# A change to a kernel

A Trainium2 kernel in raw Bass. Each change is traced through the code before it is run; then its result is given, and at the end why.

## The inputs

The reference program's inputs, by name, type and shape:

~~~text
L0_attn_x: float32 [4, 1024, 256]
L0_attn_w_attn: float32 [768, 256]
L0_attn_w_proj: float32 [256, 256]
L0_ffn_gate_w: float32 [8, 256]
L0_ffn_gate_b: float32 [8]
L0_ffn_expert_bias: float32 [8]
L0_ffn_w1: float32 [8, 256, 1024]
L0_ffn_b1: float32 [8, 1024]
L0_ffn_w2: float32 [8, 1024, 256]
L0_ffn_b2: float32 [8, 256]
~~~

## The kernel

This version passes the check below. Parts that the changes do not touch are left out, as marked.

~~~python
from contextlib import ExitStack
import concourse.bass as bass
from concourse import mybir
F32 = mybir.dt.float32
F16 = mybir.dt.float16
BF16 = mybir.dt.bfloat16
I32 = mybir.dt.int32
ALU = mybir.AluOpType
ACT = mybir.ActivationFunctionType
X_AX = mybir.AxisListType.X
B, T, D = 4, 1024, 256
NT = B * T
NC = NT // 128
CPB = T // 128
H = 16
E = 8
F = 1024
NS = NT // 128 + E - 1
XSH = 10
R = 8
LAG = 12
# ... lines 22 to 29 stand in the diff
    def up(self):
        self.n += 1
        return self.sem
def on(c):
    return 0 <= c < NC
def n_inter(c):
# ... lines 36 to 42 stand in the diff
            return ctx.enter_context(nc.sbuf_tensor(name, shape, dt))
        def sem(name):
            return ctx.enter_context(nc.semaphore(name))
        PS = [ctx.enter_context(nc.psum_tensor(f"ps{i}", [128, 512], F32)) for i in range(8)]
        W = sb("W", [128, E * 8192], F16)
        ST = sb("ST", [128, 4096], F32)
        CT = sb("CT", [128, C_N], F32)
        XR = [sb(f"XR{i}", [128, 512], F32) for i in range(R)]
# ... lines 51 to 58 stand in the diff
        nv = sb("nv", [128, 4], F32)
        nr = sb("nr", [128, 2], F32)
        DN = sb("DN", [128, 16], F32)
        tri16 = sb("tri16", [128, 128], BF16)
        one16 = sb("one16", [128, 128], BF16)
        id16 = sb("id16", [128, 128], F16)
        B1 = sb("B1", [128, E, 8], F32)
        B1S = sb("B1S", [128, E * 8], F32)
# ... lines 67 to 75 left out
        SC = sb("SC", [128, E, 2], I32)
# ... lines 77 to 84 left out
        def cc(a, n, p=128):
            return CT[0:p, a:a + n]
        def sv(i):
            return SV[:, i:i + 1].bitcast(F32)
        QK = [ar(512 * i, 512) for i in range(2)]
        QM = [ar(2048 + 512 * i, 512).rearrange("p (g o n) -> p g o n", g=2, o=2) for i in range(2)]
# ... lines 91 to 94 left out
        YT2 = ar(6400, 256)
# ... lines 96 to 99 left out
        X16 = [t[:, 0:256].bitcast(F16) for t in XR]
# ... lines 101 to 104 left out
        TRI = ar(3328, 128)
        ID32 = cc(C_ID, 128)
# ... lines 107 to 141 stand in the diff
        B2 = ar(2048, 2048)
        OUT = [ar(4096 + i * 256, 256) for i in range(3)]
        RB = [ar(4864 + i * 256, 256) for i in range(3)]
        es, es8, ids = (ar(6656 + i * NS, NS, I32) for i in range(3))
        XT16 = [ar(6144 + i * 256, 256, F16) for i in range(2)]
        H32 = [ST[:, i * 512:(i + 1) * 512] for i in range(2)]
        HH = [ST[:, 2048 + i * 256:2304 + i * 256].bitcast(F16) for i in range(4)]
# ... lines 149 to 154 stand in the diff
            return ap.rearrange("p (c o) -> p c o", o=1).broadcast_to((128, ap.shape[1], n))
        def bm(ap, n):
            return ap.rearrange("p (o c) -> p o c", o=1).broadcast_to((128, n, ap.shape[1]))
        def quarter(n):
            return (w1, w2)[n % 8 // 4][n // 8][:, n % 4 * 512:n % 4 * 512 + 512]
# ... lines 160 to 162 left out
        def weights(n):
# ... lines 164 to 166 left out
                o = ex * 8192 + q * 512
                return src, W[:, o:o + 512], W[:, o + 2048:o + 2560]
# ... lines 169 to 174 stand in the diff
                tile[0:1, s:s + n], engines=(engine,), min_val=0, max_val=(E - 1) * unit,
                skip_runtime_bounds_check_because="a slot's expert is a sum of E - 1 comparisons, each 0 or 1")
# ... lines 177 to 184 stand in the diff
        d_sca = [sem(f"d_sca{i}") for i in range(3)]
        p_ones, p_id, p_one16, p_tri, p_v32 = (sem(n) for n in ("p_ones", "p_id", "p_one16", "p_tri", "p_v32"))
        t_bmx, v_bmd, t_bma, v_eb1 = (sem(n) for n in ("t_bmx", "v_bmd", "t_bma", "v_eb1"))
        v_sq, t_sq, v_sv, a_wa, v_wa, v_bm = (sem(n) for n in ("v_sq", "t_sq", "v_sv", "a_wa", "v_wa", "v_bm"))
        names = ("sums", "na", "nn", "nb", "xh", "xl", "xt", "xTc", "qk", "relu", "exp", "phi", "km", "sc", "pv", "ktr", "kt",
                 "vg", "vh", "lg", "in", "st", "t32", "y1", "yt1", "y", "yt2", "y2", "pr", "res")
        S = {n: sem(f"s_{n}") for n in names}
# ... lines 192 to 199 stand in the diff
        def sync(e):
            def load_x(c):
                if c >= R:
                    e.wait_ge(d_scr[c % R], 16 * (c // R))
                e.dma_start(XR[c % R][:, 256:512], xr[c * 128:(c + 1) * 128, :]).then_inc(d_x[c % R], 16)
            def load_max(n):
                if n >= 4:
                    e.wait_ge(v_wmx, n - 3)
# ... lines 208 to 212 left out
            e.dma_start(WF, wall).then_inc(d_wall, 16)
            load_x(0)
            e.dma_start(CT[:, :], cst).then_inc(d_cst, 16)
            load_x(1)
            e.dma_start(TRI, tri).then_inc(d_tri, 16)
            e.dma_start(GBE[:, 0, :], gb).then_inc(d_small, 16)
            e.dma_start(GBE[:, 1, :], eb).then_inc(d_small, 16)
            e.dma_start(B1[:, :, :], b1).then_inc(d_small, 16)
            for n in range(4):
                load_max(n)
# ... lines 223 to 228 stand in the diff
                load_split(n)
            for p in range(NC + 5):
                c = p - 5
                if on(c):
                    e.wait_ge(S["res"], c + 1)
                    e.dma_start(scr[c * 128:(c + 1) * 128, :], XR[c % R][:, :]).then_inc(d_scr[c % R], 16)
                for n in (2 * p + 2, 2 * p + 3):
                    if 4 <= n < NW:
                        load_max(n)
                for n in (2 * p - 8, 2 * p - 7):
                    if 4 <= n < NW:
# ... lines 240 to 248 stand in the diff
            e.wait_ge(v_sq, 1)
            for n0, n1, bank in ((0, 512, 3), (512, 776, 4)):
# ... lines 251 to 253 left out
            def xt(c):
                e.wait_ge(S["xl"], c + 1)
                if c == 0:
                    e.wait_ge(p_id, 1)
                if c >= 1:
                    e.wait_ge(S["phi"], c)
# ... lines 260 to 264 left out
            def qk(c):
# ... lines 266 to 268 left out
                if c >= 1:
                    e.wait_ge(S["kt"], c)
                for j in range(4):
                    n = 0
                    for k in range(2):
                        for xl_, wl in ((0, 0), (1, 0), (0, 1)):
                            n += 1
                            a = e.matmul(PS[0][:, j * 128:(j + 1) * 128], WA[:, wl, k, j * 128:(j + 1) * 128],
                                         x_part(c, xl_, k), start=(n == 1), stop=(n == 6))
                a.then_inc(S["qk"], 1)
            def vg(c):
                if c >= 1:
                    e.wait_ge(S["lg"], c)
# ... lines 282 to 287 stand in the diff
                        n += 1
                        a = e.matmul(PS[1][:, 0:264], x_part(c, xl_, k), WA[:, wl, k, 512:776],
                                     start=(n == 1), stop=(n == 6))
                a.then_inc(S["vg"], 1)
            def ktr(c):
                e.wait_ge(S["phi"], c + 1)
                for g in range(2):
                    a = e.transpose(PS[0][:, g * 128:(g + 1) * 128], QK[c % 2][:, 256 + g * 128:384 + g * 128], ID32)
                a.then_inc(S["ktr"], 1)
            def scores(c):
                e.wait_ge(S["km"], c + 1)
# ... lines 299 to 306 left out
                for g in range(2):
                    for r in range(4):
                        rows = slice(32 * r, 32 * r + 32)
                        a = e.matmul(PSC[r][:, g * 256:(g + 1) * 256], QK[c % 2][rows, 256 + g * 128:384 + g * 128],
                                     QM[c % 2][rows, g], start=True, stop=True)
                a.then_inc(S["sc"], 1)
# ... lines 313 to 340 left out
            def st(c):
                if c % CPB == CPB - 1:
                    return
                e.wait_ge(S["kt"], c + 1)
                e.wait_ge(S["vh"], c + 1)
# ... lines 346 to 352 left out
            def yt1(c):
# ... lines 354 to 356 left out
                e.wait_ge(s_[0], min(c + 2, NC))
# ... lines 358 to 367 left out
            def pr(c):
                e.wait_ge(S["y2"], c + 1)
                if c == 0:
                    e.wait_ge(d_wp, 16)
                for k in range(2):
# ... lines 373 to 385 stand in the diff
                ex = p // 4 - 1
                e.wait_ge(v_mx, ex + 1)
                e.wait_ge(S["vh"], min(p - 1, NC))
                e.wait_ge(S["lg"], min(p - 1, NC))
                e.transpose(PMX, MX[:, ex, :], ID32).then_inc(t_mx, 1)
            def mxa(p):
# ... lines 392 to 395 left out
                if ex == 0:
                    e.wait_ge(p_one16, 1)
                e.matmul(PMA, ON2, MMD[:, ex, :], start=True, stop=True).then_inc(t_mxa, 1)
            for p in range(NC + 5):
                if on(p - 3):
                    scores(p - 3)
                    st(p - 3)
                if on(p - 2):
                    ktr(p - 2)
# ... lines 405 to 410 stand in the diff
                if on(p - 4):
                    yt1(p - 4)
                if on(p - 3):
                    inter(p - 3)
                mxa(p)
                if on(p - 1):
                    qk(p - 1)
                if on(p - 4):
                    yt2(p - 4)
                if on(p - 1):
                    vg(p - 1)
                if on(p - 4):
# ... lines 423 to 439 stand in the diff
                    e.wait_ge(a_tx, s)
                x16 = XG[s % NG][:, 0:256].bitcast(F16)
# ... lines 442 to 448 left out
            def g1(s, f):
                h = 2 * s + f // 4
                dst = PS[h % 4][:, (f % 4) * 128:(f % 4 + 1) * 128]
# ... lines 452 to 492 left out
        def vector(e):
# ... lines 494 to 518 left out
            e.tensor_reduce(nv[:, 1:2], PS[4][:, 0:264], X_AX, ALU.max).then_inc(dv.up(), 1)
# ... lines 520 to 522 left out
            e.tensor_scalar(ni[:, 0:1], nv[:, 2:3].bitcast(I32), 23, None, ALU.logical_shift_right).then_inc(dv.up(), 1)
# ... lines 524 to 526 left out
            e.tensor_scalar(ni[:, 0:1], ni[:, 0:1], 1.0, None, ALU.add).then_inc(dv.up(), 1)
            e.wait_ge(dv.sem, dv.n)
            e.tensor_scalar(ni[:, 0:1], ni[:, 0:1], 1, None, ALU.logical_shift_right).then_inc(dv.up(), 1)
            e.wait_ge(dv.sem, dv.n)
            e.tensor_scalar(SI[:, 0:1], ni[:, 0:1], -1.0, 205.0, ALU.mult, ALU.add)
            e.tensor_scalar(SI[:, 1:2], ni[:, 0:1], 39.0, None, ALU.add).then_inc(dv.up(), 1)
# ... lines 533 to 536 left out
            e.scalar_tensor_tensor(WA[:, 1, :, :], WF, sv(0), WA[:, 0, :, :], ALU.mult, ALU.subtract).then_inc(v_wa, 1)
            e.wait_ge(d_small, 48)
            e.tensor_reduce(BM[:, :], B1[:, :, :], X_AX, ALU.max, apply_absolute_value=True).then_inc(v_bm, 1)
            def largest_b1():
                e.wait_ge(t_bmx, 1)
                e.tensor_reduce(BMD[:, 8:9], PBX, X_AX, ALU.max).then_inc(dv.up(), 1)
                e.wait_ge(dv.sem, dv.n)
                e.tensor_scalar(BMD[:, 0:8], cc(C_ID, 8, 8), BMD[:, 8:9], None, ALU.mult).then_inc(v_bmd, 1)
            def exponent_b1():
# ... lines 546 to 548 left out
                e.tensor_scalar(EB[:, :].bitcast(I32), EB[:, :].bitcast(I32), EXP, None,
                                ALU.bitwise_and).then_inc(dv.up(), 1)
                e.wait_ge(dv.sem, dv.n)
# ... lines 552 to 557 stand in the diff
            def s_mask(c, r):
                e.wait_ge(S["sc"], c + 1)
                if c >= 1:
                    e.wait_ge(S["pv"], c)
                e.tensor_tensor(S32[r].rearrange("p (b n) -> p b n", b=4),
                                PSC[r][:, :].rearrange("p (b n) -> p b n", b=4), msk, ALU.mult).then_inc(s_[r], 1)
            def t32(c):
# ... lines 565 to 569 left out
                e.tensor_tensor(T32[:, :, :, 0:17], PS[6][:, 0:272].rearrange("p (g h e) -> p g h e", g=2, h=8),
                                mh, ALU.mult).then_inc(S["t32"], 1)
            def y(c):
# ... lines 573 to 575 left out
                e.tensor_scalar(d, o[:, :, 16:17], 1e-6, None, ALU.add).then_inc(dv.up(), 1)
# ... lines 577 to 581 left out
                e.tensor_tensor(Y32.rearrange("p (h e) -> p h e", h=16), o[:, :, 0:16],
                                d.broadcast_to((128, 16, 16)), ALU.mult).then_inc(S["y"], 1)
            def res(c):
                xb = XR[c % R]
                e.wait_ge(S["pr"], c + 1)
                e.tensor_tensor(xb[:, 256:512], PS[2][:, 256:512], xb[:, 256:512], ALU.add).then_inc(S["res"], 1)
            def w_max(n):
# ... lines 589 to 594 left out
                if n % 8 == 7:
                    e.wait_ge(v_wmx, n + 1)
                    e.tensor_reduce(MX[:, ex, :], MX8[:, :, :], X_AX, ALU.max).then_inc(v_mx, 1)
            def largest(p):
# ... lines 599 to 602 left out
                e.tensor_reduce(m, PMX, X_AX, ALU.max).then_inc(dv.up(), 1)
                e.wait_ge(dv.sem, dv.n)
                e.tensor_scalar(MMD[:, p // 4 - 1, :], cc(C_ID, 2, 2), m, None, ALU.mult).then_inc(v_mm, 1)
            def scale(p):
                if p % 4 or not 1 <= p // 4 <= E:
                    return
                ex = p // 4 - 1
                m = PMA
                e.wait_ge(t_mxa, ex + 1)
                e.tensor_scalar(m, PMA, 2.0 ** -47, 2.0 ** 113, ALU.max, ALU.min).then_inc(v_sc, 1)
                e.wait_ge(v_sc, 3 * ex + 1)
                e.tensor_scalar(m.bitcast(I32), m.bitcast(I32), EXP, None, ALU.bitwise_and).then_inc(v_sc, 1)
                e.wait_ge(v_sc, 3 * ex + 2)
                e.tensor_scalar(SC[:, ex, :], m.bitcast(I32), -1.0, 268.0 * 2 ** 23,
                                ALU.mult, ALU.add).then_inc(v_sc, 1)
            def scales_ffn():
                m, u = EM[:, :, :].bitcast(I32), float(1 << 23)
                e.wait_ge(v_sc, 3 * E)
                e.tensor_scalar(m, SC[:, :, :], -1.0, 268 * u, ALU.mult, ALU.add).then_inc(dv.up(), 1)
                e.wait_ge(dv.sem, dv.n)
                e.scalar_tensor_tensor(EH[:, :], m[:, :, 0], 9 * u, EB[:, :].bitcast(I32),
                                       ALU.add, ALU.max).then_inc(dv.up(), 1)
                e.wait_ge(dv.sem, dv.n)
                e.tensor_scalar(SB[:, :], EH[:, :], -1.0, 268 * u, ALU.mult, ALU.add)
                e.scalar_tensor_tensor(TAs[:, :, 0], m[:, :, 0], 117 * u, EH[:, :], ALU.add, ALU.subtract)
                e.scalar_tensor_tensor(TAs[:, :, 1], m[:, :, 1], -155 * u, EH[:, :], ALU.add,
                                       ALU.add).then_inc(dv.up(), 1)
                e.wait_ge(dv.sem, dv.n)
                e.tensor_scalar(TAs[:, :, :], TAs[:, :, :], u, 254 * u, ALU.max, ALU.min)
# ... lines 632 to 720 stand in the diff
                    sums(p + 2)
                if on(p - 4):
                    res(p - 4)
# ... lines 724 to 754 stand in the diff
                if s % NR == 0:
                    at.update(experts(mybir.EngineType.DVE, es, 1, s))
            def bias(s, q):
# ... lines 758 to 764 left out
                e.scalar_tensor_tensor(H32[h % 2].rearrange("p (f n) -> p f n", f=4),
                                       PS[h % 4][:, :].rearrange("p (f n) -> p f n", f=4),
                                       TAs[:, :, 0][:, bass.ds(at[s], 1)].bitcast(F32), b,
                                       ALU.mult, ALU.add).then_inc(v_h, 1)
            def low(h):
# ... lines 770 to 775 left out
                e.scalar_tensor_tensor(HL2[h % 4], H32[h % 2], 0.0, HH[h % 4], ALU.max, ALU.subtract).then_inc(v_hl, 1)
            def rest(s):
                if s == 0:
                    e.wait_ge(d_b2, 16)
# ... lines 780 to 782 left out
                e.tensor_tensor(RB[s % 3], XG[s % NG][:, 256:512], B2[:, bass.ds(at[s] * 256, 256)],
                                ALU.add).then_inc(v_rb, 1)
# ... lines 785 to 795 left out
            for s in range(NS + 2):
                if s < NS:
                    if s == 0:
                        e.wait_ge(v_es, 1)
# ... lines 800 to 808 left out
        def scalar(e):
            e.wait_ge(v_sv, 1)
            e.activation(WA[:, 0, :, :], WF, ACT.Copy, scale=sv(0)).then_inc(a_wa, 1)
            def xh(c):
                e.wait_ge(S["nb"], c + 1)
                e.activation(X16[c % R][:, 0:256], XN, ACT.Copy).then_inc(S["xh"], 1)
            def xTc(c):
# ... lines 816 to 818 left out
                e.activation(xT[c % 2][:, :], PX, ACT.Copy).then_inc(S["xTc"], 1)
            def relu(c):
                e.wait_ge(S["qk"], c + 1)
                if c >= 2:
                    e.wait_ge(S["sc"], c - 1)
                if n_inter(c - 2) > 0:
                    e.wait_ge(S["in"], n_inter(c - 2))
                e.activation(QK[c % 2], PS[0][:, :], ACT.Relu, scale=sv(1)).then_inc(S["relu"], 1)
            def exp(c):
                e.wait_ge(S["relu"], c + 1)
                e.activation(PS[0][:, :], PS[0][:, :], ACT.Exp, scale=sv(1)).then_inc(S["exp"], 1)
            def kt(c):
                e.wait_ge(S["ktr"], c + 1)
                e.wait_ge(S["xt"], min(c + 2, NC))
# ... lines 833 to 838 stand in the diff
                    e.wait_ge(p_v32, 1)
                if c >= 2:
                    e.wait_ge(S["pv"], c - 1)
# ... lines 842 to 848 stand in the diff
                    e.wait_ge(S["yt1"], c)
                e.activation(YT1, PS[5][:, :], ACT.Copy).then_inc(S["y1"], 1)
            def y2(c):
# ... lines 852 to 857 stand in the diff
                    return
                src, hi_, _ = weights(n)
                e.wait_ge(a_wsc, n + 1)
                e.activation(hi_, src, ACT.Copy).then_inc(a_whi, 1)
            def w_scale(n):
                if not 0 <= n < NW:
# ... lines 864 to 867 left out
                e.activation(src, src, ACT.Copy,
                             scale=SC[:, n // 8, n % 8 // 4:n % 8 // 4 + 1].bitcast(F32)).then_inc(a_wsc, 1)
            for p in range(NC + 5):
                if on(p - 4):
                    y1(p - 4)
                if on(p - 2):
                    vh(p - 2)
                    lg(p - 2)
                w_scale(2 * (p - 5))
                if on(p - 2):
# ... lines 878 to 893 stand in the diff
                    e.wait_ge(t_g1, 2 * (s - 2) + 2)
                e.activation(XT16[s % 2], PT, ACT.Copy).then_inc(a_tx, 1)
# ... lines 896 to 904 left out
            for s in range(NS):
                if s + 1 < NS:
                    tx(s + 1)
                high(2 * s)
# ... lines 909 to 914 stand in the diff
                r_ = rsn[:, c // 2 % 2, :, :]
# ... lines 916 to 918 left out
                e.tensor_scalar(r_[:, 1], mv[:, c % 4 - 1:c % 4 + 1, 1], 1e-5, None, ALU.add).then_inc(po.up(), 1)
                e.wait_ge(po.sem, po.n)
                e.tensor_scalar(r_[:, 0].bitcast(I32), r_[:, 1].bitcast(I32), -0.5, float(0x5f3759df),
                                ALU.mult, ALU.add).then_inc(po.up(), 1)
                e.wait_ge(po.sem, po.n)
                for k in range(3):
                    m = 1.0 if k < 2 else float(2 ** XSH)
                    e.tensor_tensor(nr[:, :], r_[:, 0], r_[:, 0], ALU.mult).then_inc(po.up(), 1)
                    e.wait_ge(po.sem, po.n)
                    e.tensor_tensor(nr[:, :], nr[:, :], r_[:, 1], ALU.mult).then_inc(po.up(), 1)
                    e.wait_ge(po.sem, po.n)
                    e.tensor_scalar(nr[:, :], nr[:, :], -0.5 * m, 1.5 * m, ALU.mult, ALU.add).then_inc(po.up(), 1)
                    e.wait_ge(po.sem, po.n)
                    a = e.tensor_tensor(r_[:, 0], r_[:, 0], nr[:, :], ALU.mult)
                    if k < 2:
                        a.then_inc(po.up(), 1)
                        e.wait_ge(po.sem, po.n)
                a.then_inc(S["nn"], 1)
            def xl(c):
# ... lines 938 to 951 stand in the diff
                src, hi, lo_ = weights(n)
                e.wait_ge(a_whi, n + 1)
                e.tensor_tensor(lo_, src, hi, ALU.subtract).then_inc(p_wlo, 1)
            for p in range(NC + 5):
                if on(p) and p % 2 == 0:
                    nn(p + 1)
                if p == 1:
                    for v in V32:
                        e.memset(v[:, :, 16:17], 1.0)
# ... lines 961 to 976 stand in the diff
            e.wait_ge(p_xg0, NG)
            for c in range(NC - R, NC):
                e.wait_ge(d_scr[c % R], 16 * (c // R + 1))
            e.wait_ge(v_ids, 1)
            def gather(s):
# ... lines 982 to 984 left out
                e.indirect_dma_start(XG[s % NG], None, scr, bass.IndirectOffsetOnAxis(ids[:, s:s + 1], 0),
                                     bounds_check=NT - 1, oob_is_err=False).then_inc(d_gat[s % NG], 16)
            def scatter(s):
                e.wait_ge(v_out, s + 1)
                e.indirect_dma_start(outr, bass.IndirectOffsetOnAxis(ids[:, s:s + 1], 0), OUT[s % 3], None,
                                     bounds_check=NT - 1, oob_is_err=False).then_inc(d_sca[s % 3], 16)
# ... lines 991 to 996 left out
            for i in range(3):
                e.wait_ge(d_sca[i], 16 * ((NS - 1 - i) // 3 + 1))
# ... lines 999 to 1004 left out
def kernel(**inputs):
# ... lines 1006 to 1011 left out
    wall = np.concatenate([inputs["L0_attn_w_attn"], inputs[p + "gate_w"]], 0)
    wall = np.ascontiguousarray(wall.T.reshape(2, 128, 776).transpose(1, 0, 2))
    wp = np.ascontiguousarray(np.asarray(inputs["L0_attn_w_proj"]).T.reshape(2, 128, 256).transpose(1, 0, 2))
    gb = np.ascontiguousarray(np.broadcast_to(np.asarray(inputs[p + "gate_b"])[None], (128, E)))
    eb = np.ascontiguousarray(np.broadcast_to(np.asarray(inputs[p + "expert_bias"])[None], (128, E)))
    w1 = np.ascontiguousarray(np.asarray(inputs[p + "w1"]).reshape(E, 2, 128, F).transpose(0, 2, 1, 3)
                              .reshape(E, 128, 2048))
    w2 = np.ascontiguousarray(np.asarray(inputs[p + "w2"]).reshape(E, 8, 128, D).transpose(0, 2, 1, 3)
                              .reshape(E, 128, 2048))
    b1 = np.ascontiguousarray(np.asarray(inputs[p + "b1"]).reshape(E, 8, 128).transpose(2, 0, 1))
    b2 = np.ascontiguousarray(np.broadcast_to(np.asarray(inputs[p + "b2"]).reshape(1, E * D), (128, E * D)))
    i = np.arange(128)
    cst = np.zeros((128, C_N), np.float32)
    cst[:, C_ID:C_ID + 128] = np.eye(128)
    cst[:, C_MASK:C_MASK + 128] = i[None, :] >= i[:, None]
    cst[:, C_ME:C_ME + 2] = (i[:, None] // 16 % 2) == np.arange(2)[None]
    cst[:, C_MH:C_MH + 8] = (i[:, None] // 16) == np.arange(8)[None]
# ... lines 1029 to 1045 stand in the diff
    program(nc, *args)
    r = _run(nc, [arrays], core_ids=[0])
    return r.results[0]["out_0"]
~~~

## The check

Each version is built for the chip and then run in the instruction-level simulator with its race detector on. The run must end, and the outputs must be finite and agree with the reference within bounds. A version can fail by a data race, a semaphore race, a deadlock, NaN or inf, wrong values, a read of memory that it has not written, or a refusal by the build. The simulator fills memory that was never written with NaN and refuses most reads of bytes that still belong to an earlier tile.

## Change 1, to the kernel above

~~~diff
--- before.py
+++ after.py
@@ -22,8 +22,8 @@
 NR = 8
 NW = 8 * E
 EXP = 255 << 23
-C_ID, C_MASK, C_ME, C_MH, C_ONE, C_WT, C_SL, C_T, C_N = (0, 128, 256, 258, 266, 274, 282, 321, 322)
-D_RST, D_P, D_ID, D_N = (0, 264, 392, 424)
+C_ID, C_MASK, C_ME, C_MH, C_ONE, C_WT, C_SL, C_E4, C_TK, C_T, C_N = (0, 128, 256, 258, 266, 274, 282, 321, 329, 361, 362)
+NONE = float(16 * NT)
 class Count:
     def __init__(self, sem):
         self.sem, self.n = sem, 0
@@ -36,7 +36,7 @@
     return c - c // CPB
 def n_state(c):
     return c + 1 - (c + 1) // CPB
-def program(nc, x, wall, wp, gb, eb, w1, b1, w2, b2, cst, cst2, tri, out):
+def program(nc, x, wall, wp, gb, eb, w1, b1, w2, b2, cst, tri, out):
     ctx = ExitStack()
     with ctx:
         def sb(name, shape, dt):
@@ -51,8 +51,15 @@
         xT = [sb(f"xT{i}", [128, 512], F16) for i in range(2)]
         WA = sb("WA", [128, 2, 2, 776], F16)
         AR = sb("AR", [128, 8960], F32)
-        L = sb("L", [128, NC, E], F32)
-        GBE = sb("GBE", [128, 2, E], F32)
+        L = sb("L", [128, 2, 4, E], F32)
+        GBE = sb("GBE", [128, 3, E], F32)
+        O16 = sb("O16", [128, 2, 4, E], BF16)
+        OX = sb("OX", [128, 2, 4, E], BF16)
+        B4 = sb("B4", [1, 4, E], BF16)
+        R1 = sb("R1", [128, 4, E], F32)
+        M1 = sb("M1", [128, 4], F32)
+        M2 = sb("M2", [128, 4], F32)
+        POS = sb("POS", [128, 4], I32)
         st6 = sb("st6", [128, 6], F32)
         mv = sb("mv", [128, 4, 2], F32)
         rsn = sb("rsn", [128, 2, 2, 2], F32)
@@ -107,35 +114,22 @@
         PSC = [PS[i] for i in (2, 3, 4, 7)]
         PMX = PS[1][0:2, 264:392]
         PMA = PS[1][:, 392:394]
+        PRK = PS[1][:, 400:432].rearrange("p (c e) -> p c e", c=4)
+        PTO = PS[1][:, 432:440]
+        PSL = PS[1][:, 0:NS]
         PBX = PS[7][0:8, 0:128]
         PBA = PS[7][:, 128:136]
         PX = PS[0][:, 256:512].bitcast(F16)
         msk = cc(C_MASK, 128).rearrange("p (o n) -> p o n", o=1).broadcast_to((128, 4, 128))
         mh = cc(C_MH, 8).rearrange("p (o h z) -> p o h z", o=1, z=1).broadcast_to((128, 2, 8, 17))
         VA = ST[:, 0:2048]
-        R1 = VA[:, 0:256].rearrange("p (c e) -> p c e", e=E)
-        R2 = VA[:, 256:512].rearrange("p (c e) -> p c e", e=E)
-        O32 = VA[:, 512:768].rearrange("p (c e) -> p c e", e=E)
-        TT = VA[:, 768:1032].rearrange("p (e c) -> p e c", e=E)
-        PI = VA[:, 1032:1296].rearrange("p (e c) -> p e c", e=E)
-        M1 = VA[:, 1296:1328]
-        M2 = VA[:, 1328:1360]
-        SLI = VA[:, 1360:1392].bitcast(I32)
-        PLI = VA[:, 1392:1424].bitcast(I32)
-        POSI = VA[:, 1424:1456].bitcast(I32)
-        NSI = VA[:, 1456:1464].bitcast(I32)
-        NSF = VA[:, 1464:1472]
-        CSF = VA[:, 1472:1480]
-        BAS = VA[:, 1480:1488]
-        O16 = VA[:, 1488:1616].bitcast(BF16)
-        O16C = O16.rearrange("p (c e) -> p c e", e=E)
-        LC = VA[:, 1624:2048]
-        EQS = VA[:, 0:624].bitcast(F16).rearrange("p (c s) -> p c s", c=32)
-        WAF = WA[:, :, :, :].rearrange("p l k n -> p (l k n)")
-        BO = WAF[:, 0:1248].rearrange("p (c s) -> p c s", c=32)
-        GE = WAF[:, 1248:1248 + 14 * NS].bitcast(F32).rearrange("p (s e) -> p s e", e=7)
-        ESF, IDZ, IDP = (WAF[:, o:o + 2 * NS].bitcast(F32) for o in (1800, 1880, 1960))
-        AO = [t[:, :].bitcast(F16).rearrange("p (c n) -> p c n", c=8) for t in XR[0:4]]
+        NSI = VA[:, 0:8].bitcast(I32)
+        NSF, CSF, DOF, GEP = (VA[:, 8 * i:8 * i + 8] for i in range(1, 5))
+        ROW = VA[:, 40:41]
+        ROI = VA[:, 41:42].bitcast(I32)
+        ESF = VA[:, 64:64 + NS]
+        GE = VA[:, 128:128 + 7 * NS].rearrange("p (s e) -> p s e", e=7)
+        TOK = VA[0:NS, 512:640]
         wt = cc(C_WT, 8)
         NG = 4
         XG = [ar(i * 512, 512) for i in range(NG)]
@@ -149,6 +143,7 @@
         HL2 = [ST[:, 3072 + i * 256:3328 + i * 256].bitcast(F16) for i in range(4)]
         PT = PS[6][:, 0:256].bitcast(F16)
         scr = nc.dram_tensor("scr", [NT, 512], F32, kind="Internal").ap()
+        lst = nc.dram_tensor("lst", [E * NT, 1], F32, kind="Internal").ap()
         outr = out.rearrange("b t d -> (b t) d")
         xr = x.rearrange("b t d -> (b t) d")
         def bc(ap, n):
@@ -169,6 +164,9 @@
             o = ex * 8192 + 4096 + q * 1024
             w = W[:, o:o + 1024].rearrange("p (f l n) -> p f l n", f=2, l=2)
             return src.rearrange("p (f n) -> p f n", f=2), w[:, :, 0], w[:, :, 1]
+        def group(p, first):
+            g = (p - first) // 4
+            return g if (p - first) % 4 == 0 and 0 <= g < NC // 4 else None
         def experts(engine, tile, unit, s):
             n = min(NR, NS - s)
             _, v = nc.values_load_multi_w_load_instructions(
@@ -177,8 +175,9 @@
             return {s + i: v[i] for i in range(n)}
         d_x = [sem(f"d_x{i}") for i in range(R)]
         d_scr = [sem(f"d_scr{i}") for i in range(R)]
-        d_wall, d_wp, d_cst, d_tri, d_small, d_cst2, d_b2 = (
-            sem(n) for n in ("d_wall", "d_wp", "d_cst", "d_tri", "d_small", "d_cst2", "d_b2"))
+        d_wall, d_wp, d_cst, d_tri, d_small, d_lst, d_tok, d_b2 = (
+            sem(n) for n in ("d_wall", "d_wp", "d_cst", "d_tri", "d_small", "d_lst", "d_tok", "d_b2"))
+        d_put = [sem(f"d_put{i}") for i in range(4)]
         d_wm = [sem(f"d_wm{i}") for i in range(4)]
         d_ws = [sem(f"d_ws{i}") for i in range(4)]
         d_gat = [sem(f"d_gat{i}") for i in range(NG)]
@@ -192,8 +191,9 @@
         s_ = [sem(f"s_s{i}") for i in range(4)]
         v_wmx, a_wsc, a_whi, p_wlo = (sem(n) for n in ("v_wmx", "a_wsc", "a_whi", "p_wlo"))
         v_mx, t_mx, v_mm, t_mxa, v_sc, v_ffn = (sem(n) for n in ("v_mx", "t_mx", "v_mm", "t_mxa", "v_sc", "v_ffn"))
-        v_o16, t_cnt, v_es, v_bo, v_ao, t_ids, v_ids, p_xg0 = (
-            sem(n) for n in ("v_o16", "t_cnt", "v_es", "v_bo", "v_ao", "t_ids", "v_ids", "p_xg0"))
+        p_none, v_gb, v_o16, p_ox, t_rk, v_pos, p_pos, v_row, t_ids, v_ids, v_es, p_xg0 = (
+            sem(n) for n in ("p_none", "v_gb", "v_o16", "p_ox", "t_rk", "v_pos", "p_pos", "v_row", "t_ids", "v_ids",
+                             "v_es", "p_xg0"))
         v_rb, t_tx, a_tx, v_out, t_g2 = (sem(f"f_{n}") for n in ("rb", "ptx", "tx", "out", "g2"))
         t_g1, v_h, a_hh, v_hl, t_hd = (sem(f"f_{n}") for n in ("g1", "h", "hh", "hl", "hd"))
         dv, po = Count(sem("dv")), Count(sem("po"))
@@ -223,6 +223,8 @@
             for c in range(2, 4):
                 load_x(c)
             e.dma_start(WPF, wp).then_inc(d_wp, 16)
+            e.wait_ge(p_none, 1)
+            e.dma_start(lst.rearrange("(p n) o -> p (n o)", p=128), YT2).then_inc(d_lst, 16)
             for c in range(4, R):
                 load_x(c)
             for n in range(4):
@@ -240,9 +242,6 @@
                         load_split(n)
                 if on(c) and c + R < NC:
                     load_x(c + R)
-                if p == NC:
-                    e.wait_ge(v_wmx, NW)
-                    e.dma_start(LC, cst2).then_inc(d_cst2, 16)
             e.dma_start(B2, b2).then_inc(d_b2, 16)
         def tensor(e):
             e.wait_ge(p_ones, 1)
@@ -282,6 +281,8 @@
                     e.wait_ge(S["vh"], c)
                 if (c + 1) // 4 >= 1:
                     e.wait_ge(v_sc, 3 * ((c + 1) // 4))
+                if group(c + 1, 6) is not None:
+                    e.wait_ge(v_pos, group(c + 1, 6) + 1)
                 n = 0
                 for k in range(2):
                     for xl_, wl in ((0, 0), (0, 1), (1, 0)):
@@ -373,13 +374,23 @@
                     a = e.matmul(PS[2][:, 256:512], YT2[:, k * 128:(k + 1) * 128], WPF[:, k, :],
                                  start=(k == 0), stop=(k == 1))
                 a.then_inc(S["pr"], 1)
-            def counts():
-                e.wait_ge(S["kt"], NC)
-                e.wait_ge(p_tri, 1)
-                e.wait_ge(v_o16, 2)
-                e.matmul(PS[0][:, 0:256], tri16[:, :], O16, start=True, stop=True)
-                e.wait_ge(p_one16, 1)
-                e.matmul(PS[0][:, 256:512], one16[:, :], O16, start=True, stop=True).then_inc(t_cnt, 1)
+            def place(p):
+                g = group(p, 6)
+                if g is None:
+                    return
+                e.wait_ge(v_o16, g + 1)
+                e.wait_ge(p_ox, g + 1)
+                if g == 0:
+                    e.wait_ge(p_tri, 1)
+                    e.wait_ge(p_one16, 1)
+                e.wait_ge(S["vh"], min(p - 1, NC))
+                e.wait_ge(S["lg"], min(p - 1, NC))
+                e.matmul(PRK, tri16[:, :], O16[:, g % 2], start=True, stop=False)
+                e.matmul(PRK, one16[:, :], OX[:, g % 2], start=False, stop=False)
+                a = e.matmul(PRK, one16[0:1, :], B4[:, :, :], start=False, stop=True)
+                if g == NC // 4 - 1:
+                    a = e.matmul(PTO, one16[:, :], OX[:, (g + 1) % 2, 0, :], start=True, stop=True)
+                a.then_inc(t_rk, 1)
             def mx(p):
                 if p % 4 or not 1 <= p // 4 <= E:
                     return
@@ -405,6 +416,7 @@
                 if on(p - 1):
                     xt(p - 1)
                 mx(p)
+                place(p)
                 if p == 2:
                     e.wait_ge(v_bmd, 1)
                     e.matmul(PBA, ONF[0:8, :], BMD[:, 0:8], start=True, stop=True).then_inc(t_bma, 1)
@@ -423,17 +435,12 @@
                     pr(p - 4)
                 if on(p - 3):
                     pv(p - 3)
-                if p == NC + 2:
-                    counts()
                 if p == 1:
                     e.wait_ge(v_bm, 1)
                     e.transpose(PBX, BM[:, :], ID32).then_inc(t_bmx, 1)
-            e.wait_ge(v_bo, 1)
-            for c in range(NC):
-                if c % 8 == 0:
-                    e.wait_ge(v_ao, c // 8 + 1)
-                a = e.matmul(PS[1][:, 0:NS], AO[c // 8][:, c % 8, :], BO[:, c, :], start=(c == 0), stop=(c == NC - 1))
-            a.then_inc(t_ids, 1)
+            e.wait_ge(d_tok, 16)
+            e.wait_ge(v_row, 1)
+            e.transpose(PSL, TOK, cc(C_ID, NS, NS)).then_inc(t_ids, 1)
             def tx(s):
                 e.wait_ge(d_gat[s % NG], 16 * (s // NG + 1))
                 if s >= 1:
@@ -552,6 +559,8 @@
                 e.tensor_scalar(EB[:, :].bitcast(I32), EB[:, :].bitcast(I32), float(1 << 23), None,
                                 ALU.add).then_inc(dv.up(), 1)
                 e.wait_ge(dv.sem, dv.n)
+            def biases():
+                e.tensor_tensor(GBE[:, 2, :], GBE[:, 0, :], GBE[:, 1, :], ALU.add).then_inc(v_gb, 1)
             def phi(c):
                 e.wait_ge(S["exp"], c + 1)
                 e.scalar_tensor_tensor(QK[c % 2], PS[0][:, :], 1.0, QK[c % 2], ALU.min, ALU.add).then_inc(S["phi"], 1)
@@ -632,89 +641,91 @@
                 e.tensor_tensor(B1S[:, :].rearrange("p (x f) -> p x f", x=E), B1[:, :, :],
                                 SB[:, :].bitcast(F32).rearrange("p (x o) -> p x o", o=1).broadcast_to((128, E, 8)),
                                 ALU.mult).then_inc(v_ffn, 1)
-            def pick(c0, c1):
-                n = c1 - c0
-                w = wt.rearrange("p (o e) -> p o e", o=1).broadcast_to((128, n, E))
-                r1, r2, o32, m1, m2 = R1[:, c0:c1, :], R2[:, c0:c1, :], O32[:, c0:c1, :], M1[:, c0:c1], M2[:, c0:c1]
-                if c0 == 0:
-                    e.memset(TT[:, :, 0:1], 0.0)
-                e.wait_ge(S["lg"], c1)
-                e.tensor_tensor(r2, L[:, c0:c1, :], bm(GBE[:, 0, :], n), ALU.add).then_inc(dv.up(), 1)
-                e.wait_ge(dv.sem, dv.n)
-                e.tensor_tensor(r1, r2, bm(GBE[:, 1, :], n), ALU.add).then_inc(dv.up(), 1)
-                e.wait_ge(dv.sem, dv.n)
-                e.tensor_reduce(m1, r1, X_AX, ALU.max).then_inc(dv.up(), 1)
-                e.wait_ge(dv.sem, dv.n)
-                e.tensor_tensor(r2, r1, bc(m1, E), ALU.is_equal).then_inc(dv.up(), 1)
-                e.wait_ge(dv.sem, dv.n)
-                e.tensor_tensor(r2, r2, w, ALU.mult).then_inc(dv.up(), 1)
-                e.wait_ge(dv.sem, dv.n)
-                e.tensor_reduce(m2, r2, X_AX, ALU.max).then_inc(dv.up(), 1)
-                e.wait_ge(dv.sem, dv.n)
-                e.tensor_tensor(o32, bc(m2, E), w, ALU.is_equal).then_inc(dv.up(), 1)
-                e.wait_ge(dv.sem, dv.n)
-                e.tensor_copy(O16C[:, c0:c1, :], o32).then_inc(v_o16, 1)
-            def bases():
-                e.wait_ge(t_cnt, 1)
-                e.tensor_copy(TT[:, :, 1:NC + 1],
-                              PS[0][:, 256:512].rearrange("p (c e) -> p e c", e=E)).then_inc(dv.up(), 1)
-                e.wait_ge(dv.sem, dv.n)
-                e.wait_ge(d_cst2, 16)
-                e.tensor_tensor_scan(VA[:, 1032:1296], LC[:, D_RST:D_RST + 264], VA[:, 768:1032], 0.0,
-                                     ALU.mult, ALU.add).then_inc(dv.up(), 1)
-                e.wait_ge(dv.sem, dv.n)
-                e.tensor_scalar(NSI, PI[:, :, NC], 127.0, None, ALU.add).then_inc(dv.up(), 1)
+            def pick(p):
+                g = group(p, 5)
+                if g is None:
+                    return
+                l, o = L[:, g % 2], O16[:, g % 2]
+                w = wt.rearrange("p (o e) -> p o e", o=1).broadcast_to((128, 4, E))
+                if g == 0:
+                    e.wait_ge(v_gb, 1)
+                e.wait_ge(S["lg"], 4 * g + 4)
+                e.tensor_tensor(R1[:, :, :], l, bm(GBE[:, 2, :], 4), ALU.add).then_inc(dv.up(), 1)
+                e.wait_ge(dv.sem, dv.n)
+                e.tensor_reduce(M1[:, :], R1[:, :, :], X_AX, ALU.max).then_inc(dv.up(), 1)
+                e.wait_ge(dv.sem, dv.n)
+                e.tensor_tensor(R1[:, :, :], R1[:, :, :], bc(M1[:, :], E), ALU.is_equal).then_inc(dv.up(), 1)
+                e.wait_ge(dv.sem, dv.n)
+                e.tensor_tensor(R1[:, :, :], R1[:, :, :], w, ALU.mult).then_inc(dv.up(), 1)
+                e.wait_ge(dv.sem, dv.n)
+                e.tensor_reduce(M1[:, :], R1[:, :, :], X_AX, ALU.max).then_inc(dv.up(), 1)
+                e.wait_ge(dv.sem, dv.n)
+                if g >= 2:
+                    e.wait_ge(t_rk, g - 1)
+                    e.wait_ge(p_ox, g - 1)
+                e.tensor_tensor(o, bc(M1[:, :], E), w, ALU.is_equal).then_inc(v_o16, 1)
+            def own(p):
+                g = group(p, 6)
+                if g is None:
+                    return
+                e.wait_ge(t_rk, g + 1)
+                e.tensor_tensor(R1[:, :, :], PRK, O16[:, g % 2], ALU.mult).then_inc(dv.up(), 1)
+                e.wait_ge(dv.sem, dv.n)
+                if g >= 1:
+                    e.wait_ge(p_pos, g)
+                e.tensor_reduce(M2[:, :], R1[:, :, :], X_AX, ALU.add).then_inc(v_pos, 1)
+            def slots():
+                e.wait_ge(t_rk, NC // 4)
+                e.wait_ge(v_wmx, NW)
+                e.tensor_scalar(NSI, PTO, 127.0, None, ALU.add).then_inc(dv.up(), 1)
                 e.wait_ge(dv.sem, dv.n)
                 e.tensor_scalar(NSI, NSI, 7, None, ALU.logical_shift_right).then_inc(dv.up(), 1)
                 e.wait_ge(dv.sem, dv.n)
                 e.tensor_copy(NSF, NSI).then_inc(dv.up(), 1)
                 e.wait_ge(dv.sem, dv.n)
-                e.tensor_tensor_scan(CSF, cc(C_ONE, 8), NSF, 0.0, ALU.mult, ALU.add).then_inc(dv.up(), 1)
-                e.wait_ge(dv.sem, dv.n)
-                e.tensor_tensor(BAS, CSF, NSF, ALU.subtract).then_inc(dv.up(), 1)
-                e.wait_ge(dv.sem, dv.n)
-                e.tensor_scalar(BAS, BAS, 128.0, None, ALU.mult).then_inc(dv.up(), 1)
-                e.wait_ge(dv.sem, dv.n)
-            def ranks():
-                e.tensor_tensor(PI[:, :, 0:NC], PI[:, :, 0:NC], bc(BAS, NC), ALU.add).then_inc(dv.up(), 1)
-                e.wait_ge(dv.sem, dv.n)
-                e.tensor_tensor(R1, PS[0][:, 0:256].rearrange("p (c e) -> p c e", e=E),
-                                PI[:, :, 0:NC].rearrange("p e c -> p c e"), ALU.add).then_inc(dv.up(), 1)
-                e.wait_ge(dv.sem, dv.n)
-                e.tensor_tensor(R1, R1, O32, ALU.mult).then_inc(dv.up(), 1)
-                e.wait_ge(dv.sem, dv.n)
-                e.tensor_reduce(M1, R1, X_AX, ALU.add).then_inc(dv.up(), 1)
-                e.wait_ge(dv.sem, dv.n)
-                e.tensor_copy(POSI, M1).then_inc(dv.up(), 1)
-                e.wait_ge(dv.sem, dv.n)
-                e.tensor_scalar(SLI, POSI, 7, None, ALU.logical_shift_right).then_inc(dv.up(), 1)
-                e.tensor_scalar(PLI, POSI, 127, None, ALU.bitwise_and).then_inc(dv.up(), 1)
-                e.wait_ge(dv.sem, dv.n - 1)
-                e.tensor_copy(M1, SLI).then_inc(dv.up(), 1)
-                e.wait_ge(dv.sem, dv.n - 1)
-                e.tensor_copy(M2, PLI).then_inc(dv.up(), 1)
-                e.wait_ge(dv.sem, dv.n - 1)
-                e.tensor_tensor(EQS, bm(cc(C_SL, NS), NC), bc(M1, NS), ALU.is_equal).then_inc(dv.up(), 1)
-                e.wait_ge(dv.sem, dv.n)
+                e.tensor_tensor_scan(CSF, cc(C_ONE, 8), NSF, 0.0, ALU.mult, ALU.add)
+                e.tensor_scalar(DOF, NSF, -1.0, float(NT // 128), ALU.mult, ALU.add).then_inc(dv.up(), 1)
+                e.wait_ge(dv.sem, dv.n)
+                e.tensor_scalar(GEP, CSF, cc(C_T, 1), None, ALU.is_le).then_inc(dv.up(), 1)
+                e.wait_ge(dv.sem, dv.n)
+                e.tensor_tensor(GEP, GEP, DOF, ALU.mult).then_inc(dv.up(), 1)
+                e.wait_ge(dv.sem, dv.n)
+                e.tensor_reduce(ROW, GEP[:, 0:7], X_AX, ALU.add).then_inc(dv.up(), 1)
+                e.wait_ge(dv.sem, dv.n)
+                e.tensor_tensor(ROI, ROW, cc(C_T, 1), ALU.add)
+                e.memset(TOK, NONE).then_inc(v_row, 1)
+                e.tensor_tensor(GE, bc(cc(C_SL, NS), 7), bm(CSF[:, 0:7], NS), ALU.is_ge).then_inc(dv.up(), 1)
+                e.wait_ge(dv.sem, dv.n)
+                e.tensor_reduce(ESF, GE, X_AX, ALU.add).then_inc(dv.up(), 1)
+                e.wait_ge(dv.sem, dv.n)
+            def of_slots():
+                e.wait_ge(S["xl"], NC)
+                e.tensor_copy(es[:, :], ESF)
+                e.tensor_scalar(es8[:, :], ESF, 8192.0, None, ALU.mult).then_inc(v_es, 1)
+                e.wait_ge(t_ids, 1)
+                e.tensor_copy(ids[:, :], PSL).then_inc(v_ids, 1)
             for p in range(NC + 5):
                 if on(p - 2):
                     phi(p - 2)
                 if p == 2:
                     largest_b1()
+                    biases()
                 if on(p - 3):
                     s_mask(p - 3, 0)
                     s_mask(p - 3, 1)
                 largest(p)
+                own(p)
                 if on(p - 4):
                     y(p - 4)
+                scale(p)
                 if on(p - 3):
                     s_mask(p - 3, 2)
                     s_mask(p - 3, 3)
                     t32(p - 3)
-                scale(p)
                 if on(p) and p > 0:
                     nb(p)
                 w_max(2 * p)
+                pick(p)
                 if p == 2:
                     exponent_b1()
                 if on(p + 2):
@@ -724,31 +735,9 @@
                 if on(p + 2):
                     na(p + 2)
                 w_max(2 * p + 1)
-                if p == NC:
-                    pick(0, NC - 1)
-                if p == NC + 1:
-                    pick(NC - 1, NC)
                 if p == NC + 2:
-                    bases()
-                if p == NC + 3:
-                    ranks()
-            e.tensor_tensor(BO, EQS, bc(LC[:, D_ID:D_ID + 32], NS), ALU.mult).then_inc(v_bo, 1)
-            for g in range(4):
-                e.wait_ge(d_scr[g], 16 * (NC // R))
-                e.tensor_tensor(AO[g], bm(LC[:, D_P:D_P + 128], 8), bc(M2[:, 8 * g:8 * g + 8], 128),
-                                ALU.is_equal).then_inc(v_ao, 1)
-            e.tensor_tensor(GE, bc(cc(C_SL, NS), 7), bm(CSF[:, 0:7], NS), ALU.is_ge).then_inc(dv.up(), 1)
-            e.wait_ge(dv.sem, dv.n)
-            e.tensor_reduce(ESF, GE, X_AX, ALU.add).then_inc(dv.up(), 1)
-            e.wait_ge(t_ids, 1)
-            pid = PS[1][:, 0:NS]
-            e.tensor_scalar(IDZ, pid, 0.0, 2048.0, ALU.is_equal, ALU.mult).then_inc(dv.up(), 1)
-            e.wait_ge(dv.sem, dv.n)
-            e.scalar_tensor_tensor(IDP, pid, 0.0, IDZ, ALU.is_gt, ALU.subtract).then_inc(dv.up(), 1)
-            e.wait_ge(dv.sem, dv.n)
-            e.scalar_tensor_tensor(ids[:, :], pid, 2048.0, IDP, ALU.add, ALU.subtract).then_inc(v_ids, 1)
-            e.tensor_copy(es[:, :], ESF)
-            e.tensor_scalar(es8[:, :], ESF, 8192.0, None, ALU.mult).then_inc(v_es, 1)
+                    slots()
+            of_slots()
             scales_ffn()
             at = {}
             def expert(s):
@@ -833,6 +822,14 @@
                 if n_state(c - 2) > 0:
                     e.wait_ge(S["st"], n_state(c - 2))
                 e.activation(KT32[c % 2], PS[0][:, 0:256], ACT.Copy).then_inc(S["kt"], 1)
+            def km(c):
+                e.wait_ge(S["phi"], c + 1)
+                if c >= 2:
+                    e.wait_ge(S["sc"], c - 1)
+                for o in range(2):
+                    a = e.activation(QM[c % 2][:, :, o, :], QK[c % 2][:, 0:256].rearrange("p (g n) -> p g n", g=2),
+                                     ACT.Copy, scale=cc(C_ME + o, 1))
+                a.then_inc(S["km"], 1)
             def vh(c):
                 e.wait_ge(S["vg"], c + 1)
                 if c == 0:
@@ -842,7 +839,9 @@
                 e.activation(V32[c % 2][:, :, 0:16], PS[1][:, 0:256].rearrange("p (h e) -> p h e", h=16), ACT.Copy,
                              scale=sv(1)).then_inc(S["vh"], 1)
             def lg(c):
-                e.activation(L[:, c, :], PS[1][:, 256:264], ACT.Copy, scale=sv(1)).then_inc(S["lg"], 1)
+                if c >= 8:
+                    e.wait_ge(v_o16, c // 4 - 1)
+                e.activation(L[:, c // 4 % 2, c % 4, :], PS[1][:, 256:264], ACT.Copy, scale=sv(1)).then_inc(S["lg"], 1)
             def y1(c):
                 e.wait_ge(S["pv"], c + 1)
                 if c >= 1:
@@ -852,6 +851,8 @@
                 e.wait_ge(S["yt2"], c + 1)
                 if c >= 1:
                     e.wait_ge(S["pr"], c)
+                if c == 0:
+                    e.wait_ge(d_lst, 16)
                 e.activation(YT2, PS[2][:, 0:256], ACT.Copy).then_inc(S["y2"], 1)
             def w_hi(n):
                 if not 0 <= n < NW:
@@ -878,16 +879,18 @@
                     kt(p - 2)
                 if on(p - 1):
                     xTc(p - 1)
+                if on(p - 2):
+                    km(p - 2)
                 w_hi(2 * (p - 5))
                 w_scale(2 * (p - 5) + 1)
-                w_hi(2 * (p - 5) + 1)
                 if on(p - 4):
                     y2(p - 4)
-                if on(p):
-                    xh(p)
                 if on(p - 1):
                     relu(p - 1)
                     exp(p - 1)
+                if on(p):
+                    xh(p)
+                w_hi(2 * (p - 5) + 1)
             def tx(s):
                 e.wait_ge(t_tx, s + 1)
                 if s >= 2:
@@ -909,6 +912,7 @@
                 high(2 * s + 1)
         def gpsimd(e):
             e.memset(ONF, 1.0).then_inc(p_ones, 1)
+            e.memset(YT2, NONE).then_inc(p_none, 1)
             e.wait_ge(d_cst, 16)
             e.tensor_copy(id16[:, :], cc(C_ID, 128)).then_inc(p_id, 1)
             def nn(c):
@@ -938,14 +942,36 @@
                 e.wait_ge(S["xh"], c + 1)
                 x16 = X16[c % R]
                 e.tensor_tensor(x16[:, 256:512], XN, x16[:, 0:256], ALU.subtract).then_inc(S["xl"], 1)
-            def km(c):
-                e.wait_ge(S["phi"], c + 1)
-                if c >= 2:
-                    e.wait_ge(S["sc"], c - 1)
-                for o in range(2):
-                    a = e.tensor_scalar(QM[c % 2][:, :, o, :], QK[c % 2][:, 0:256].rearrange("p (g n) -> p g n", g=2),
-                                        cc(C_ME + o, 1), None, ALU.mult)
-                a.then_inc(S["km"], 1)
+            def ahead(p):
+                g = group(p, 5)
+                if g is None:
+                    return
+                e.wait_ge(v_o16, g + 1)
+                if g >= 1:
+                    e.wait_ge(t_rk, g)
+                for i in range(4):
+                    dst = OX[:, g % 2, i + 1] if i < 3 else OX[:, (g + 1) % 2, 0]
+                    a = e.tensor_tensor(dst, OX[:, g % 2, i], O16[:, g % 2, i], ALU.add)
+                    if i < 3:
+                        a.then_inc(po.up(), 1)
+                        e.wait_ge(po.sem, po.n)
+                a.then_inc(p_ox, 1)
+            def rows(p):
+                g = group(p, 6)
+                if g is None:
+                    return
+                e.wait_ge(v_pos, g + 1)
+                if g >= 1:
+                    for i in range(4):
+                        e.wait_ge(d_put[i], 16 * g)
+                e.tensor_copy(POS[:, :], M2[:, :]).then_inc(p_pos, 1)
+                e.wait_ge(p_pos, g + 1)
+            def put(c):
+                if c == 0:
+                    e.wait_ge(d_lst, 16)
+                e.indirect_dma_start(lst, bass.IndirectOffsetOnAxis(POS[:, c % 4:c % 4 + 1], 0),
+                                     cc(C_TK + c, 1), None, bounds_check=E * NT - 1,
+                                     oob_is_err=False).then_inc(d_put[c % 4], 16)
             def w_lo(n):
                 if not 0 <= n < NW:
                     return
@@ -961,16 +987,33 @@
                         e.memset(v[:, :, 17:32], 0.0)
                     e.memset(T32[:, :, :, :], 0.0).then_inc(p_v32, 1)
                     e.memset(one16[:, :], 1.0)
+                    e.memset(OX[:, 0, 0, :], 0.0)
+                    e.tensor_copy(B4[:, :, :], cc(C_E4, 8, 1).rearrange("p (o e) -> p o e", o=1)
+                                  .broadcast_to((1, 4, E)))
                     e.wait_ge(t_sq, 1)
                     e.memset(ON2, 1.0).then_inc(p_one16, 1)
+                    e.wait_ge(p_one16, 1)
                     e.wait_ge(d_tri, 16)
                     e.tensor_copy(tri16[:, :], TRI).then_inc(p_tri, 1)
-                if on(p - 2):
-                    km(p - 2)
+                ahead(p)
+                rows(p)
+                if p < NC + 2:
+                    if on(p - 6):
+                        put(p - 6)
+                elif p == NC + 2:
+                    for c in range(NC - 4, NC):
+                        put(c)
                 w_lo(2 * (p - 5))
                 if on(p):
                     xl(p)
                 w_lo(2 * (p - 5) + 1)
+                if p == NC + 2:
+                    e.wait_ge(v_row, 1)
+                    for i in range(4):
+                        e.wait_ge(d_put[i], 16 * (NC // 4))
+                    e.indirect_dma_start(TOK, None, lst.rearrange("(r n) o -> r (n o)", n=128),
+                                         bass.IndirectOffsetOnAxis(ROI[0:NS, :], 0), bounds_check=E * NT // 128 - 1,
+                                         oob_is_err=False).then_inc(d_tok, 16)
             e.wait_ge(S["pv"], NC)
             for i in range(NG):
                 e.memset(XG[i], 0.0).then_inc(p_xg0, 1)
@@ -1029,17 +1072,14 @@
     cst[:, C_ONE:C_ONE + 8] = 1.0
     cst[:, C_WT:C_WT + 8] = 8 - np.arange(8)[None]
     cst[:, C_SL:C_SL + NS] = np.arange(NS)[None]
-    cst2 = np.zeros((128, D_N), np.float32)
-    cst2[:, D_P:D_P + 128] = i[None]
-    t = np.arange(32)[None] * 128 + i[:, None]
-    cst2[:, D_ID:D_ID + 32] = np.where(t < 2048, t - 2048, t - 2047)
-    cst2[:, D_RST:D_RST + 264] = (np.arange(264) % 33 != 0)[None]
+    cst[:, C_E4:C_E4 + 8] = (np.arange(8) * NT)[None]
+    cst[:, C_TK:C_TK + NC] = np.arange(NC)[None] * 128 + i[:, None]
     tri = (i[:, None] < i[None, :]).astype(np.float32)
     cst[:, C_T] = i
     nc = _bacc.Bacc("TRN2", target_bir_lowering=False, num_devices=1)
     arrays, args = {}, []
     for name, a in (("x", x), ("wall", wall), ("wp", wp), ("gb", gb), ("eb", eb), ("w1", w1), ("b1", b1),
-                    ("w2", w2), ("b2", b2), ("cst", cst), ("cst2", cst2), ("tri", tri)):
+                    ("w2", w2), ("b2", b2), ("cst", cst), ("tri", tri)):
         arrays[f"in_{name}"] = a
         args.append(nc.dram_tensor(f"in_{name}", a.shape, _mybir.dt.from_np(a.dtype), kind="ExternalInput").ap())
     args.append(nc.dram_tensor("out_0", (B, T, D), _mybir.dt.float32, kind="ExternalOutput").ap())
~~~

### Trace

1. The diff, in order.
- Constants: C_E4=321, C_TK=329, C_T=361, C_N=362; NONE=65536; `cst2` goes.
- SBUF: L becomes [128,2,4,8]; GBE gains a row; O16, OX, B4, R1, M1, M2 and POS are new.
- PSUM bank 1: PRK 400:432, PTO 432:440, PSL 0:39.
- ST: VA is re-cut, with TOK at 512:640. DRAM: `lst` [32768,1].
- Semaphores: d_lst, d_tok, d_put[4], p_none, v_gb, p_ox, t_rk, v_pos, p_pos, v_row.
- Sync fills `lst` from YT2 and drops the LC load.
- PE: `vg` waits v_pos; `place` replaces `counts`; one transpose replaces the 32 id matmuls.
- DVE: biases, grouped pick, own, slots, of_slots; `scale` moves ahead of s_mask 2 and 3.
- ACT: km arrives, `lg` uses a ring, y2(0) waits d_lst, xh and a w_hi move later.
- Pool: ahead, rows, put, the TOK gather; km leaves.

2. Constants and space. 329+32=361, and one column ends at 362. L shrinks from 1024 to 256 bytes per partition. The new small tiles total about 0.5 KB and CT grows 160 bytes, so space is no issue.

3. Fill of `lst`. YT2 is 128×256=32768 words, equal to E*NT. The pool memset raises p_none, which sync awaits. y2(0) awaits d_lst before overwriting YT2, and put(0) awaits d_lst before scattering. Could WF, loaded at the start, share columns 6400:6656? Its placement is in a left-out line, so this stays open without evidence of a fault.

4. Logit ring. lg(8) at p=10 overwrites half 0 and waits `v_o16, c // 4 - 1`=1. That increment is pick(0)'s last write, after dv waits behind its L reads. lg(31) needs v_o16≥6, given at p=25. `pick` for g runs at p=5+4g and waits lg≥4g+4; lg(4g+3) is issued by ACT in that same p, after vh, with no wait on pick. The last pick is at p=33.

5. O16 and OX. O16[g%2] is rewritten only after t_rk≥g-1 and p_ox≥g-1, covering place and ahead of g-2. `ahead` g writes OX[g%2] entries 1 to 3 and OX[(g+1)%2] entry 0. The latter is the half place(g-1) read, and `e.wait_ge(t_rk, g)` covers it. Does ahead(g+1) read entry 0 without waiting on p_ox? It awaits t_rk≥g+1, and place(g) awaited p_ox≥g+1, so the chain holds. The first zero in OX and B4 precede ON2's memset in a FIFO; pool and PE both await p_one16. Completion requires all eight cores, so earlier pool work is finished too.

6. Rank arithmetic. tri16 is strict, so PRK is earlier tokens in the chunk, plus earlier chunks through OX, plus 4096e through B4. OX holds at most 32 and 4096·0..7 needs three significant bits, so bf16 is exact; the sum is fp32. All three matmuls write the same columns, start then accumulate. The Trainium skill's PSUM page says `first_mm` clears the whole bank's bits over the quadrants; is another group open in bank 1? vg finished its start-to-stop run earlier in PE order, and PTO starts after PRK stopped. No partial sum is lost.

7. Bank 1 collisions. At p=6, place awaits vh and lg≥5, so ACT has read vg(4). DVE's PMX and PMA reads of p=4 ended before vg(3), which awaited v_sc≥3. After place, vg(5) awaits v_pos≥1, raised behind own's dv wait on its PRK read. At p=10 the counts are vh≥9 and v_pos≥2. At p=34, vh and lg≥32 cover vg(31), which itself awaited v_sc≥24. No vg follows. PSL is written after v_row, which follows the PTO read, and g1 cannot reach PS[1] before v_ids through gather.

8. POS and scatters. own awaits p_pos≥g before rewriting M2. rows(g) awaits each d_put[i]≥16g; group g-1's last put was issued at p=4g+5, one trip before. So each d_put has one transfer in flight. Puts run 0..27 for p=6..33, then 28..31 at p=34. Can two puts in flight hit one word of `lst`? expert·4096+rank is unique per token.

9. slots. `v_wmx, NW` is own-engine and already reached at p=31, so VA is free of weight stage. Slot t of expert e needs row 32e+t−sum NS(<e), which equals t plus the sum of (32−NS) over experts with CSF≤t; ROI forms exactly that. Rows past 255 are skipped and keep TOK's NONE. Unused positions hold NONE=65536, beyond NT−1, so gather and scatter skip them. ROI has no increment of its own, but the later memset in DVE's FIFO raises v_row.

10. Gather and ids. Pool awaits v_row and all d_put≥128, then loads [39,128] by ROI. PE awaits d_tok and v_row, transposes with a 39×39 identity into [128,39], and DVE copies to ids after t_ids. es goes out only after xl≥NC. ESF, GE and TOK do not overlap (64:103, 128:401, 512:640); H32 overwrites them only after t_ids.

11. km on ACT. Copy with an fp32 [128,1] scale has precedent in sv(1), and out and in are both [128,2,128]. Is CT loaded? phi(0) descends from xt(0), which awaited p_id and hence d_cst. km(p-2) awaits phi(p-2), DVE's first work of p; scores(p-2) uses it next trip. relu(c+2) awaits sc≥c+1, which scores(c) raises behind its own wait km≥c+1.

12. Moved calls and cycles. scale(p) awaits mxa(p), behind yt1(p-4) and inter(p-3) on PE. yt1 needs s_[0]≥p-2, already issued. inter's waits are left out; its state input would be t32 of the previous chunk, but that is not printed. xh(p) after exp(p-1) needs only nb(p); xl(p) then feeds xt(p) a trip later. w_lo odd follows xl on pool, matching w_hi after xh. At p=34 pool waits on v_row; DVE's path to slots needs pr(30) and t_rk 8, and the pool work for both was issued before that wait. No cycle is seen.

13. Biases. GBE rows 0 and 1 are read after d_small 48, and v_gb gates pick. Summing the two biases first changes rounding in the last bit, able to flip only near-exact ties.

14. Weighing. The riskiest new access is place's write into bank 1 between vg groups; `e.wait_ge(v_pos, group(c + 1, 6) + 1)` and the vh/lg waits close it. The unseen placement of WF and inter's waits keep some doubt. The forecast is that the version passes.

Verdict before the run: it passes the check (chance of passing: 80 in 100).

### Result

The version passed the check.

## Why change 1 passed

A near version failed with a semaphore race:

~~~text
SemaphoreRace: Pool (I-21371) waits for semaphore $124 d_put0 >= 16, which can be met by Pool (I-21161) (incremented it to 16) and also by Pool (I-21267) (incremented it to 32): on hardware the wait may pass after either.
~~~

From that version to this one:

~~~diff
--- before.py
+++ after.py
@@ -60,5 +60,5 @@
         M1 = sb("M1", [128, 4], F32)
         M2 = sb("M2", [128, 4], F32)
-        POS = sb("POS", [128, 2, 4], I32)
+        POS = sb("POS", [128, 4], I32)
         st6 = sb("st6", [128, 6], F32)
         mv = sb("mv", [128, 4, 2], F32)
@@ -962,13 +962,13 @@
                     return
                 e.wait_ge(v_pos, g + 1)
-                if g >= 2:
+                if g >= 1:
                     for i in range(4):
-                        e.wait_ge(d_put[i], 16 * (g - 1))
-                e.tensor_copy(POS[:, g % 2], M2[:, :]).then_inc(p_pos, 1)
+                        e.wait_ge(d_put[i], 16 * g)
+                e.tensor_copy(POS[:, :], M2[:, :]).then_inc(p_pos, 1)
                 e.wait_ge(p_pos, g + 1)
             def put(c):
                 if c == 0:
                     e.wait_ge(d_lst, 16)
-                e.indirect_dma_start(lst, bass.IndirectOffsetOnAxis(POS[:, c // 4 % 2, c % 4:c % 4 + 1], 0),
+                e.indirect_dma_start(lst, bass.IndirectOffsetOnAxis(POS[:, c % 4:c % 4 + 1], 0),
                                      cc(C_TK + c, 1), None, bounds_check=E * NT - 1,
                                      oob_is_err=False).then_inc(d_put[c % 4], 16)
~~~

The place where the near version broke is the reuse of `POS` and `d_put` between groups of scatters. `rows(g)` must not rewrite `POS` while earlier `put` transfers may still be running. The line that keeps it right is `e.wait_ge(d_put[i], 16 * g)`. Group g-1's last `put` is issued at p=4g+5 and `rows(g)` runs at p=4g+6, so 16·g is every increment issued on `d_put[i]` so far. Each semaphore therefore has at most one transfer in flight, and only one completion can meet the wait.

The near version kept two halves of `POS` and waited for `16 * (g - 1)` from `g >= 2`. At g=2 that is 16, with `put(0)` and `put(4)` both already issued on `d_put[0]`. The message names a wait for `d_put0 >= 16` that I-21161 (to 16) and I-21267 (to 32) can both meet; these are likely `put(0)` and `put(4)`, and the wait likely the one in `rows(2)`.

The deciding rule comes from the message and agrees with the Trainium skill's DMA page: two DMAs in flight on one semaphore let an early engine increment of the later one fill the count. The chip effect of the near version was not run.

The trace in hindsight. The forecast was right. Step 8 decided it: `rows(g)` waits for each `d_put[i]` at 16·g and the last `put` of the previous group falls at p=4g+5, so one transfer is in flight per semaphore. Steps 3 and 12 left two doubts open on unprinted lines, the placement of `WF` and the waits of `inter`; the pass settles both for the simulator: no race with the `YT2` fill and no deadlock.

To carry over. When indirect scatters share a semaphore per index slot, check that each wait counts every DMA already issued on that semaphore, unless the increment of an uncounted one is ordered after the wait or after the increments that the wait counts; a double-buffered index tile with a wait one group behind leaves two in flight on it.
